# A change to a kernel

A Trainium2 kernel in raw Bass. Each change is traced through the code before it is run; then its result is given, and at the end why.

## The inputs

From the reference program:

~~~python
kernel_name = 'mk_conv_seq_d4_conv_nchw256_r2_3ae6a3'
~~~

The reference program's inputs, by name, type and shape:

~~~text
x: float32 [4, 128, 96, 96]
L0_conv_mag_w: float32 [128, 128]
L0_conv_mag_b: float32 [128]
L0_conv_phase_w: float32 [256, 256]
L0_conv_phase_b: float32 [256]
L0_conv_mag_gamma: float32 [128]
L0_conv_mag_beta: float32 [128]
L0_conv_mag_mean: float32 [128]
L0_conv_mag_var: float32 [128]
L0_conv_phase_gamma: float32 [256]
L0_conv_phase_beta: float32 [256]
L0_conv_phase_mean: float32 [256]
L0_conv_phase_var: float32 [256]
L0_conv_alpha: float32 [1]
L1_conv_cv1_w: float32 [64, 128]
L1_conv_cv1_b: float32 [64]
L1_conv_scale_w: float32 [1, 64, 1, 1]
L1_conv_in_proj_w: float32 [128, 64]
L1_conv_conv_w: float32 [64, 1, 3, 3]
L1_conv_conv_b: float32 [64]
L1_conv_x_proj_w: float32 [4, 10, 64]
L1_conv_dt_w: float32 [4, 64, 8]
L1_conv_dt_b: float32 [4, 64]
L1_conv_A_logs: float32 [256, 1]
L1_conv_Ds: float32 [256]
L1_conv_ln_g: float32 [64]
L1_conv_ln_b: float32 [64]
L1_conv_out_proj_w: float32 [64, 64]
L1_conv_cv2_w: float32 [128, 64]
L1_conv_cv2_b: float32 [128]
L2_conv_cpe1_w: float32 [128, 1, 3, 3]
L2_conv_cpe1_b: float32 [128]
L2_conv_n1_g: float32 [128]
L2_conv_n1_b: float32 [128]
L2_conv_inproj_w: float32 [128, 128]
L2_conv_inproj_b: float32 [128]
L2_conv_actproj_w: float32 [128, 128]
L2_conv_actproj_b: float32 [128]
L2_conv_dwc_w: float32 [128, 1, 3, 3]
L2_conv_dwc_b: float32 [128]
L2_conv_qk_w: float32 [128, 256]
L2_conv_qk_b: float32 [256]
L2_conv_lepe_w: float32 [128, 1, 3, 3]
L2_conv_lepe_b: float32 [128]
L2_conv_outproj_w: float32 [128, 128]
L2_conv_outproj_b: float32 [128]
L2_conv_cpe2_w: float32 [128, 1, 3, 3]
L2_conv_cpe2_b: float32 [128]
L2_conv_n2_g: float32 [128]
L2_conv_n2_b: float32 [128]
L2_conv_fc1_w: float32 [128, 512]
L2_conv_fc1_b: float32 [512]
L2_conv_fc2_w: float32 [512, 128]
L2_conv_fc2_b: float32 [128]
L3_conv_weight: float32 [128, 128, 3, 3]
~~~

## The kernel

This version passes the check below. Parts that the changes do not touch are left out, as marked.

~~~python
from contextlib import ExitStack
import numpy as np
import concourse.bass as bass
from concourse import mybir
F32 = mybir.dt.float32
BF16 = mybir.dt.bfloat16
ACT = mybir.ActivationFunctionType
ALU = mybir.AluOpType
ds = bass.ds
P = 128
CM = 64
ROWS = 8
# ... lines 13 to 18 left out
TAPS = [(0, 0), (0, -1), (0, 1), (-1, 0), (1, 0), (-1, -1), (-1, 1), (1, -1), (1, 1)]
# ... lines 20 to 30 left out
def pipelined(eng, count, stages):
    deepest = max(lag for lag, _ in stages)
    def step(t, parity, whole):
        for lag, stage in stages:
            if whole or 0 <= t - lag < count:
                stage(t - lag, (parity - lag) % 2)
    start = min(deepest + 1, count)
    pairs = (count - 1 - start) // 2
    for t in range(start):
        step(t, t % 2, False)
    if pairs >= 2:
        with eng.Fori(0, pairs, 1) as k:
            for u in range(2):
                step(2 * k + (start + u), (start + u) % 2, True)
        start += 2 * pairs
    for t in range(start, count + deepest):
        step(t, t % 2, False)
def build(nc, t, out):
    B, _, S, _ = t["x"].shape
    NB = S // ROWS
    N = S * S
    BLK = ROWS * S
    HC = HALF * S
# ... lines 54 to 56 left out
    QUARTER = BLK // 4
    def done(i, b):
        return i * NB + (b + (1 + CREDIT))
# ... lines 60 to 64 left out
    with ctx:
        def sb(name, shape, dt=F32):
            return ctx.enter_context(nc.sbuf_tensor(name, shape, dt))
        def sem(name):
            return ctx.enter_context(nc.semaphore(name))
        psum = ctx.enter_context(nc.psum_tensor("psum", [P, 8, BANK], F32))
        def pair(bank):
            return psum[:, bank:bank + 2, 0:HC]
        def rows_of(ap):
            return ap.rearrange("p a (r w) -> p a r w", w=S)
        R = [sb(f"region{k}", [P, REGION]) for k in range(4)]
        def padded(k):
            return R[k][:, 0:SP * SP].rearrange("p (h w) -> p h w", w=SP)
        def flat(k, b):
            return R[k][:, ds(BLK * b, BLK)]
        def prow(k, b, dh=0, dw=0, rows=ROWS, skip=0):
            return padded(k)[:, ds(ROWS * b + (1 + dh + skip), rows), 1 + dw:1 + dw + S]
        work = sb("work", [P, 8 * BLK])
        relu_tiles = sb("relu_tiles", [P, 2 * BLK])
        def tile(n):
            return work[:, n * BLK:(n + 1) * BLK]
        def region_tile(k, n):
            return R[k][:, n * BLK:(n + 1) * BLK]
        def halves(ap):
            return ap.rearrange("p (a c) -> p a c", a=2)
        def by_rows(ap):
            return ap.rearrange("p (a r w) -> p a r w", a=2, w=S)
        names = {}
        def mat(name, cols=P, rows=P, dt=F32):
            names[name] = sb("m_" + name, [rows, cols], dt)
            return names[name]
# ... lines 96 to 101 stand in the diff
        ph_a, ph_b, magT = mat("ph_a"), mat("ph_b"), mat("magT")
        w_xc, w_z = mat("w_xc"), mat("w_z")
        same_half = mat("same_half")
        dwl1 = mat("dwl1")
        w_dt = [mat(f"w_dt{n}") for n in range(2)]
        w_B = [mat(f"w_B{n}") for n in range(2)]
        w_C = [mat(f"w_C{n}") for n in range(2)]
        cen64 = mat("cen64")
        w_l1out = mat("w_l1out")
        convs = ("cpe1", "dwc", "lepe", "cpe2")
        diag = {c: [mat(f"{c}_{n}") for n in range(9 - CHAIN)] for c in convs}
        w_in, w_act, w_q, w_out = mat("w_in"), mat("w_act"), mat("w_q"), mat("w_out")
        w_k = mat("w_k")
        kbias = mat("kbias")
        kv, kv_rot, kmean = mat("kv"), mat("kv_rot"), mat("kmean")
        fc1 = mat("fc1", 4 * P)
        fc2 = mat("fc2", 4 * P)
        w3 = mat("w3", 9 * P, dt=BF16)
        def tapped(i, conv, b):
            return i * (4 * NB) + (b + (convs.index(conv) * NB + 1 + CREDIT))
        def termed(i, conv, b):
# ... lines 123 to 130 left out
        def col(name, n=0, rows=slice(0, P)):
            return cols[rows, at[name] + n:at[name] + n + 1]
        def tap_weight(conv, tap):
            return col("taps", 9 * convs.index(conv) + tap_column(tap))
        def chain_tap(eng, i, conv, n, k, tile_of):
            def stage(b, p):
                tgt = by_row(tile_of(p))
                eng.wait_ge(tap_done[n - 1], tapped(i, conv, b))
                eng.scalar_tensor_tensor(out=tgt, in0=prow(k, b, *TAPS[n]), scalar=tap_weight(conv, TAPS[n]), in1=tgt,
                                         op0=ALU.mult, op1=ALU.add).then_inc(tap_done[n], 1)
            return stage
        def chain_tile(conv, n, p):
            return region_tile(0, 2 * n + p) if conv == "cpe2" else tile((0, 4, 6)[n] + p)
        block_signals = []
        def signal(name, owner):
            s = sem(name)
            block_signals.append((s, owner))
            return s
        setup_loaded = sem("setup_loaded")
        late_loaded = sem("late_loaded")
# ... lines 151 to 156 stand in the diff
        l0_mm = signal("l0_mm", "p")
        l0_relu = signal("l0_relu", "a")
        l0_out = signal("l0_out", "v")
        a_mm = signal("a_mm", "p")
# ... lines 161 to 168 left out
        for d in "fr":
            c_sets.append({k: signal(f"c{d}_{k}", o) for k, o in (
                ("dt", "p"), ("B", "p"), ("C", "p"), ("abs", "a"), ("exp", "a"), ("relu", "a"), ("log", "a"), ("step", "v"),
# ... lines 172 to 178 left out
        d_log = signal("d_log", "a")
        d_rstd = signal("d_rstd", "a")
        d_norm = signal("d_norm", "v")
        d_gate = signal("d_gate", "g")
# ... lines 183 to 189 stand in the diff
        e2_conv = signal("e2_conv", "p")
        e2_sum = signal("e2_sum", "v")
        e2_v = signal("e2_v", "a")
        f1_stage = signal("f1_stage", "a")
# ... lines 194 to 203 left out
        f1_tab = [sem(f"f1_tab{n}") for n in range(2)]
        image_begun = sem("image_begun")
        kv_pe = sem("kv_pe")
        kv_vec = sem("kv_vec")
# ... lines 208 to 224 left out
        f2_tab = [sem(f"f2_tab{n}") for n in range(2)]
# ... lines 226 to 229 left out
        g_tap7 = signal("g_tap7", "v")
        g_t = signal("g_t", "v")
        g_yc = signal("g_yc", "p")
        g_sq = signal("g_sq", "a")
# ... lines 234 to 239 stand in the diff
        h_scale = signal("h_scale", "a")
        h_store = [sem(f"h_store{n}") for n in range(2)]
        borders = sem("borders")
        term_done = {n: sem(f"term_done{n}") for n in TERM_TAPS}
        tap_done = [sem(f"tap_done{n}") for n in range(CHAIN)]
        l0_steps = sem("l0_steps")
        l0_join = sem("l0_join")
        setup_steps = sem("setup_steps")
        def credit(eng, owner):
# ... lines 249 to 251 left out
            for n, s in enumerate(tap_done):
# ... lines 253 to 270 left out
        kb_row = R[1][0:1, 1792:1920]
        w3_nat = R[2][:, 0:9 * P]
        w3_T = R[2][:, 9 * P:18 * P]
        raw_in = R[3][:, 128:256]
# ... lines 275 to 281 stand in the diff
            (rhs_l1[:, 0:64], t["inprojT"][:, 0:64]), (rhs_l1[:, 64:128], t["inprojT"][:, 0:64]),
            (rhs_l1[:, 128:192], t["inprojT"][:, 64:128]), (rhs_l1[:, 192:256], t["inprojT"][:, 64:128]),
            (cv1, t["cv1_w"]), (opj2[:, 0:64], t["out_proj"]), (opj2[:, 64:128], t["out_proj"]), (cv2T, t["cv2T"]),
            (raw_in, t["inproj_w"]), (raw_act, t["actproj_w"]), (raw_fc1, t["fc1_w"]),
            (fc2[:, :].rearrange("p (j o) -> p j o", j=4), t["fc2_w"].rearrange("(j p) o -> p j o", p=P)),
            (w_q[:, :], t["qk_w"][:, 0:P]), (w_k[:, :], t["qk_w"][:, P:2 * P]),
            (w_out[:, :], t["outproj_w"]), (kb_row, t["kb_row"]), (half_ones, t["c_half"]),
# ... lines 289 to 296 left out
        for sweep in range(2):
            for half in range(2):
                for what in range(2):
                    c0 = P * (2 * sweep + what) + CM * half
                    late_loads.append((bc_r[half:half + 1, c0:c0 + CM],
                                       t["x_proj"][2 * sweep + half, RANK + what:RANK + what + 1, :]))
        def scan_tap(n):
            return (-1, n - 1) if n < 3 else (1, n - 4)
        def by_row(ap):
            return ap.rearrange("p (r w) -> p r w", w=S)
# ... lines 307 to 312 left out
        def tok_table(p, which):
            v = region_tile(3, 6 + p).rearrange("p (s n j) -> p s n j", s=2, n=NT)[:, which]
            return v.unsqueeze(3).broadcast_to((P, NT, CM, 2))
# ... lines 316 to 320 left out
            return R[1][:, :].bitcast(BF16)[:, 0:SP * SP].rearrange("p (h w) -> p h w", w=SP)
        def pad_rows(k, b, parts, up=0):
            return padded(k)[parts, ds(ROWS * b + (1 - up), ROWS), 1:1 + S].rearrange("p (a r) w -> p a r w", a=2)
# ... lines 324 to 329 stand in the diff
        pair_sum = [R[2][:, (8 + 2 * p) * QUARTER:(10 + 2 * p) * QUARTER] for p in range(2)]
        quad_sum = [quarter(12 + p) for p in range(2)]
        low_pos = [quarter(14 + p) for p in range(2)]
        low_wide = [R[2][:, (16 + 2 * p) * QUARTER:(18 + 2 * p) * QUARTER] for p in range(2)]
        high = [R[2][:, 5 * BLK + p * 9 * S:5 * BLK + (p + 1) * 9 * S].rearrange("p (r w) -> p r w", w=S)
                for p in range(2)]
        hs_pos = [R[2][:, (30 + 4 * p) * QUARTER:(34 + 4 * p) * QUARTER] for p in range(2)]
        hs_neg = [R[2][:, (38 + 4 * p) * QUARTER:(42 + 4 * p) * QUARTER] for p in range(2)]
        low_neg = [quarter(46 + p) for p in range(2)]
        out_low = R[2][:, 48 * QUARTER:50 * QUARTER]
# ... lines 340 to 381 left out
        def _(g):
            credit(g, "g")
            g.wait_ge(ready, 1)
            with g.Fori(0, B, 1) as i:
                def clear_frame(image, last=1):
# ... lines 387 to 389 left out
                    g.memset(image[:, 1:SP - last, SP - 1:SP], 0.0).then_inc(borders, 1)
# ... lines 391 to 414 left out
                def gate(b, p):
                    z = flat(1, b)[0:CM]
                    g.wait_ge(d_norm, done(i, b))
                    g.tensor_tensor(z, tile(2 + p)[0:CM], z, ALU.mult).then_inc(d_gate, 1)
                pipelined(g, NB, [(0, gate)])
                def add_term(conv, n):
                    def stage(b, p):
                        g.wait_ge(term_done[n], termed(i, conv, b))
                        g.wait_ge(tap_done[n - 1], tapped(i, conv, b))
# ... lines 424 to 442 left out
                def turned(b, p):
# ... lines 444 to 446 left out
                    g.tensor_tensor(region_tile(3, 4 + p), tile(p), region_tile(3, 2 * p), ALU.mult).then_inc(f2_qc, 1)
                    g.tensor_tensor(region_tile(3, 6 + p), tile(p), region_tile(3, 2 * p + 1), ALU.mult).then_inc(f2_qs, 1)
                def ta(b, p):
# ... lines 450 to 453 left out
                    g.tensor_tensor(tile(2 + p), tile(2 + p), flat(2, b), ALU.mult).then_inc(f2_ta, 1)
# ... lines 455 to 461 left out
        def _(a):
# ... lines 463 to 470 left out
            a.activation(col("l1_A1"), col("l1_A1"), ACT.Exp).then_inc(setup_act, 1)
            a.wait_ge(ready, 1)
            with a.Fori(0, B, 1) as i:
# ... lines 474 to 482 left out
                def silu_z(b, p):
                    a.wait_ge(a_mm, done(i, b))
                    a.activation(pad_rows(3, b, slice(CM, P), up=1), rows_of(pair(3))[CM:P], ACT.Identity,
                                 bias=col("xc_b", rows=slice(CM, P)))
                    a.activation(halves(flat(1, b)), pair(5), ACT.Silu, bias=col("z_b")).then_inc(a_act, 1)
                a.wait_ge(borders, i * 5 + 1)
                pipelined(a, NB, [(3, silu_z), (0, relus)])
                def silu_u(b, p):
# ... lines 491 to 493 left out
                    a.activation(turned.rearrange("p (a r) w -> p a r w", a=2), rows_of(pair(2 * p))[CM:P], ACT.Silu,
                                 bias=col("l1_cb", rows=slice(CM, P))).then_inc(b_act, 1)
# ... lines 496 to 504 left out
                for sweep in range(2):
                    c = c_sets[sweep]
                    def soft(b, p):
# ... lines 508 to 512 left out
                        a.activation(halves(tile(p)), pair(2 * p), ACT.Abs, bias=col(f"l1_dtb{sweep}")).then_inc(c["abs"], 1)
                        a.wait_ge(c["abs"], done(i, b))
                        a.activation(tile(p), tile(p), ACT.Exp, scale=-1.0).then_inc(c["exp"], 1)
                        a.wait_ge(c["step"], done(i, b - 2))
                        a.activation(halves(relu_tiles[:, BLK * p:BLK * (p + 1)]), pair(2 * p), ACT.Relu,
                                     bias=col(f"l1_dtb{sweep}")).then_inc(c["relu"], 1)
                        a.wait_ge(c["exp"], done(i, b))
                        a.activation(tile(p), tile(p), ACT.Ln, bias=col("one")).then_inc(c["log"], 1)
                    def decay(b, p):
                        a.wait_ge(c["step"], done(i, b))
                        a.wait_ge(c["hc" if sweep == 0 else "y"], done(i, b - 2))
                        a.activation(tile(4 + p), tile(p), ACT.Exp, scale=col(f"l1_A{sweep}")).then_inc(c["decay"], 1)
# ... lines 525 to 530 left out
                def squares(b, p):
                    a.wait_ge(d_yc, done(i, b))
                    a.wait_ge(d_norm, done(i, b - 2))
                    a.activation(halves(tile(p)), pair(2 * p), ACT.Square).then_inc(d_sq, 1)
                def root(b, p):
                    a.wait_ge(d_var, done(i, b))
                    a.activation(halves(tile(p)), pair(4), ACT.Ln, bias=col("eps")).then_inc(d_log, 1)
                    a.wait_ge(d_log, done(i, b))
                    a.activation(tile(p), tile(p), ACT.Exp, scale=-0.5).then_inc(d_rstd, 1)
                a.preload_act_table_set("natural_log_exp_and_others")
                all_done(a, i, c_sets[1]["y"])
                pipelined(a, NB, [(0, turned), (2, root), (1, squares)])
                def first_tap(conv, k, tile_of, free):
                    def stage(b, p):
                        free(b)
                        a.activation(by_row(tile_of(p)), prow(k, b), ACT.Identity, scale=tap_weight(conv, TAPS[0]),
                                     bias=col(conv + "_b")).then_inc(tap_done[0], 1)
                    return stage
                def terms(conv, k, lag, rows, used):
                    def free(b):
                        a.wait_ge(tap_done[1], tapped(i, conv, b - 2))
                        a.wait_ge(rows, done(i, following(b)))
                    return [(lag, first_tap(conv, k, lambda p: chain_tile(conv, 0, p), free))] +\
                        [(lag, term(conv, n, k, used)) for n in TERM_TAPS]
                def term(conv, n, k, used):
                    def stage(b, p):
                        if n == TERM_TAPS[-1]:
                            a.wait_ge(used, done(i, b - 2))
                        else:
                            a.wait_ge(tap_done[n + 1], tapped(i, conv, b - 2))
                        a.activation(by_row(chain_tile(conv, n, p)), prow(k, b, *TAPS[n]), ACT.Copy,
                                     scale=tap_weight(conv, TAPS[n])).then_inc(term_done[n], 1)
# ... lines 563 to 575 stand in the diff
                def silu_act(b, p):
                    a.wait_ge(e2_mm, done(i, b))
                    a.activation(halves(flat(2, b)), pair(2), ACT.Silu, bias=col("act_o")).then_inc(e2_act, 1)
                def silu_v(b, p):
                    a.wait_ge(e2_sum, done(i, b))
                    a.activation(prow(0, b), by_row(tile(2 + p)), ACT.Silu).then_inc(e2_v, 1)
                a.wait_ge(borders, i * 5 + 3)
                pipelined(a, NB, terms("dwc", 3, 3, e2_ti, e2_sum) + [(5, silu_v), (0, silu_act)])
                def stage(b, p):
                    a.wait_ge(e2_v, done(i, b))
                    a.wait_ge(f1_mm, done(i, b - 2))
                    a.activation(by_row(region_tile(3, p)), prow(0, b), ACT.Copy).then_inc(f1_stage, 1)
                def key_exp(b, p):
                    kin = token_psum(p)
                    a.wait_ge(f1_min, done(i, b))
                    a.activation(tile(2 + p), tile(2 + p), ACT.Exp).then_inc(f1_exp, 1)
# ... lines 592 to 596 left out
                def query_exp(b, p):
                    a.wait_ge(f2_q, done(i, b))
                    a.wait_ge(f2_phi, done(i, b - 2))
                    a.activation(halves(region_tile(3, 8 + p)), pair(0), ACT.Relu, scale=-1.0, bias=col("q_nb"))\
                        .then_inc(f2_min, 1)
                    a.wait_ge(f2_min, done(i, b))
                    a.activation(region_tile(3, 8 + p), region_tile(3, 8 + p), ACT.Exp, scale=-1.0).then_inc(f2_exp, 1)
                def reciprocal(b, p):
                    a.wait_ge(f2_den, done(i, b))
                    a.activation(halves(region_tile(3, 10 + p)), pair(2), ACT.Ln, bias=col("tiny")).then_inc(f2_log, 1)
                    a.wait_ge(f2_log, done(i, b))
                    a.activation(region_tile(3, 10 + p), region_tile(3, 10 + p), ACT.Exp, scale=-1.0).then_inc(f2_z, 1)
                all_done(a, i, f1_kv)
                a.preload_act_table_set("natural_log_exp_and_others")
                tap = first_tap("lepe", 0, lambda p: tile(4 + p), lambda b: a.wait_ge(f2_lepe, done(i, b - 2)))
# ... lines 612 to 625 stand in the diff
                        a.activation(halves(tile(4 + j)), pair(0), ACT.Gelu, bias=col("fc1_o", j)).then_inc(g_gelu, 1)
                    return stage
                def sign(b, p):
                    a.wait_ge(g_x3, done(i, b))
                    a.activation(signs()[:, ds(ROWS * b + 1, ROWS), 1:1 + S],
                                 flat(3, b).rearrange("p (r w) -> p r w", w=S), ACT.Sign).then_inc(g_sign, 1)
                all_done(a, i, f2_lepe, f2_sum)
                tap, first, second = terms("cpe2", 1, 0, f2_t2, g_t)
                pipelined(a, NB, [(4, gelu(0)), tap, (6, sign), (4, gelu(1)), first, second, (4, gelu(2)), (3, g_root),
                                  (4, gelu(3)), (2, g_squares)])
                def scale_out(b, p):
                    a.wait_ge(h_mm, done(i, b))
                    a.wait_ge(h_store[p], landed(i, b, p))
                    a.activation(halves(tile(p)), pair(2 * p), ACT.Copy, scale=col("w3_s")).then_inc(h_scale, 1)
                pipelined(a, NB, [(0, scale_out)])
        @block.tensor
        def _(pe):
# ... lines 643 to 654 left out
            pe.matmul(psum[:, 3, 0:1], rhs_l1[:, 0:P], col("l1_cv1b", rows=slice(0, CM)), start=True, stop=True)
            pe.matmul(psum[:, 3, 1:2], rhs_l1[:, P:2 * P], col("l1_cv1b", rows=slice(0, CM)), start=True, stop=True)
            pe.matmul(psum[:, 3, 2:3], raw_in, col("n1_b"), start=True, stop=True)
            pe.matmul(psum[:, 3, 3:4], raw_act, col("n1_b"), start=True, stop=True)
# ... lines 659 to 670 stand in the diff
            def image_rows(k, b, dh=0, dw=0):
                return lambda s: prow(k, b, dh, dw, rows=HALF, skip=HALF * s)
            def static(ap):
                return lambda s: ap[:, HC * s:HC * (s + 1)]
            def taps(conv, k, b):
                return [(d, image_rows(k, b, *tap)) for d, tap in zip(diag[conv], TAPS[CHAIN:])]
            with pe.Fori(0, B, 1) as i:
                def l0(b, p):
                    pe.wait_ge(l0_high, done(i, b))
                    pe.wait_ge(l0_relu, done(i, b - 1))
                    product(0, [(ph_a, lambda s: high[p][:, 1 + HALF * s:1 + HALF * (s + 1), :]),
                                    (ph_b, lambda s: high[p][:, HALF * s:HALF * (s + 1), :])])
                    pe.matmul(psum[:, 2, 0:QUARTER], magT[:, :], low_wide[p][:, 0::2], start=True, stop=True)\
                        .then_inc(l0_mm, 1)
                def xz(b, p):
# ... lines 686 to 688 left out
                    product(3, [(w_xc, image_rows(0, b))])
                    product(5, [(w_z, image_rows(0, b))]).then_inc(a_mm, 1)
# ... lines 691 to 697 left out
                for sweep in range(2):
                    c = c_sets[sweep]
                    def dt(b, p):
                        pe.wait_ge(c["relu"], done(i, b - 2))
                        product(2 * p, [(w_dt[sweep], flat_rows(2, sweep_block(sweep, b)))]).then_inc(c["dt"], 1)
                    def bc(b, p):
# ... lines 704 to 707 left out
                        product(4, [(w_B[sweep], flat_rows(2, sweep_block(sweep, b)))]).then_inc(c["B"], 1)
                        pe.wait_ge(c["hc"], done(i, b - 1))
                        product(6, [(w_C[sweep], flat_rows(2, sweep_block(sweep, b)))]).then_inc(c["C"], 1)
                    all_done(pe, i, b_act if sweep == 0 else c_sets[0]["relu"])
                    pipelined(pe, NB, [(0, dt), (3, bc)])
                def yc(b, p):
# ... lines 714 to 716 left out
                    product(2 * p, [(cen64, static(tile(4 + p)))]).then_inc(d_yc, 1)
                def var(b, p):
                    pe.wait_ge(d_sq, done(i, b))
                    pe.wait_ge(d_log, done(i, b - 1))
                    product(4, [(avg128, static(tile(p)))]).then_inc(d_var, 1)
                def l1_out(b, p):
                    pe.wait_ge(d_gate, done(i, b))
                    pe.wait_ge(d_out, done(i, b - 1))
                    product(6, [(w_l1out, flat_rows(1, b))]).then_inc(d_mm, 1)
                pipelined(pe, NB, [(4, l1_out), (2, var), (1, yc)])
                def convolve(b, p):
                    pe.wait_ge(e1["t"], done(i, b - 1))
                    pe.wait_ge(d_out, done(i, following(b)))
# ... lines 730 to 743 stand in the diff
                    product(0, [(w_in, flat_rows(2, b))])
                    product(2, [(w_act, flat_rows(2, b))]).then_inc(e2_mm, 1)
                def dwc(b, p):
                    pe.wait_ge(e2_ti, done(i, following(b)))
                    pe.wait_ge(e2_sum, done(i, b - 2))
                    product(4 + 2 * p, taps("dwc", 3, b)).then_inc(e2_conv, 1)
                all_done(pe, i, e1["tn"])
                pipelined(pe, NB, [(4, dwc), (0, in_act)])
                def keys(b, p):
# ... lines 753 to 756 left out
                    for n in range(NT):
                        tokens = region_tile(3, p)[:, P * n:P * (n + 1)]
                        pe.matmul(kin[:, n, 0:P], tokens, w_k[:, :], start=True, stop=True)
                        last = pe.transpose(kin[:, n, P:2 * P], tokens, ident[:, :])
                    last.then_inc(f1_mm, 1)
                def kv_sum(b, p):
# ... lines 763 to 765 left out
                    for n in range(NT):
                        first = isinstance(b, int) and b == 0 and n == 0
                        final = isinstance(b, int) and b == NB - 1 and n == NT - 1
                        last = pe.matmul(psum[:, 6, 0:2 * P], tile(4 + p)[:, P * n:P * (n + 1)], kcs(p)[:, n, :],
                                         start=first, stop=final)
                    last.then_inc(f1_kv, 1)
# ... lines 772 to 779 left out
                for n in range(NT):
                    last = pe.matmul(psum[:, 6, 300:301], tile(6)[:, P * n:P * (n + 1)], col("one"),
                                     start=(n == 0), stop=(n == NT - 1))
                last.then_inc(kv_pe, 1)
# ... lines 784 to 789 left out
                def query(b, p):
                    pe.wait_ge(f2_phi, done(i, b - 1))
                    product(0, [(w_q, image_rows(0, b))]).then_inc(f2_q, 1)
                def convolve(b, p):
                    pe.wait_ge(f2_lepe, done(i, b - 1))
                    product(6, taps("lepe", 0, b)).then_inc(f2_conv, 1)
                def attend(b, p):
# ... lines 797 to 799 left out
                    product(2, [(kmean, static(tile(p)))]).then_inc(f2_den, 1)
# ... lines 801 to 803 left out
                    product(4, [(kv, static(region_tile(3, 4 + p))), (kv_rot, static(region_tile(3, 6 + p)))])\
                        .then_inc(f2_num, 1)
                def project(b, p):
# ... lines 807 to 809 left out
                    product(2, [(w_out, static(tile(2 + p)))]).then_inc(f2_out, 1)
                pipelined(pe, NB, [(2, attend), (4, project), (0, query), (1, convolve)])
                def g_centre(b, p):
                    pe.wait_ge(g_t, done(i, b))
                    pe.wait_ge(g_tn, done(i, b - 1))
# ... lines 815 to 822 stand in the diff
                            pe.wait_ge(g_tn, done(i, b))
                        pe.wait_ge(g_gelu, steps(i, b, 4, 4 * CREDIT + j))
                        product(0, [(fc1[:, P * j:P * (j + 1)], flat_rows(2, b))]).then_inc(g_fc1, 1)
                    return stage
                def down(j):
                    def stage(b, p):
                        if j == 0:
                            pe.wait_ge(g_x3, done(i, b - 1))
                        pe.wait_ge(g_gelu, steps(i, b, 4, 4 * CREDIT + j + 1))
                        for s in range(2):
                            last = pe.matmul(psum[:, 4 + s, 0:HC], fc2[:, P * j:P * (j + 1)], static(tile(4 + j))(s),
                                             start=(j == 0), stop=(j == 3))
                        if j == 3:
# ... lines 836 to 842 stand in the diff
                    for s in range(2):
                        for n, (dh, dw) in enumerate(TAPS):
                            k = tap_column((dh, dw))
                            last = pe.matmul(psum[:, 2 * p + s, 0:HC], w3[:, P * k:P * (k + 1)],
                                             signs()[:, ds(ROWS * b + (1 + dh + HALF * s), HALF), 1 + dw:1 + dw + S],
                                             start=(n == 0), stop=(n == 8))
                    last.then_inc(h_mm, 1)
# ... lines 850 to 852 left out
        def _(v):
# ... lines 854 to 872 left out
            for name, root_name in (("mag", "root"), ("ph", "root2")):
                link(v.reciprocal(col(root_name), col(root_name)))
                link(v.tensor_tensor(col(name + "_s"), col(name + "_gamma"), col(root_name), ALU.mult))
                link(v.tensor_tensor(col(name + "_o"), col(name + "_b"), col(name + "_mean"), ALU.subtract))
                link(v.tensor_tensor(col(name + "_o"), col(name + "_o"), col(name + "_s"), ALU.mult))
                link(v.tensor_tensor(col(name + "_o"), col(name + "_o"), col(name + "_beta"), ALU.add))
                link(v.tensor_scalar(col(name + "_ns"), col(name + "_s"), -1.0, None, ALU.mult))
                link(v.tensor_scalar(col(name + "_no"), col(name + "_o"), -1.0, None, ALU.mult))
            v.tensor_scalar(col("nalpha"), col("alpha"), -1.0, None, ALU.mult)
            for n in range(2):
                v.tensor_scalar(col(f"l1_A{n}"), col(f"l1_A{n}"), -1.0, None, ALU.mult)
            v.tensor_scalar(col("w3_s"), col("w3_s"), 1.0 / (9 * P), None, ALU.mult)
            v.tensor_scalar(col("q_b1"), col("q_b"), 1.0, None, ALU.add)
            v.tensor_scalar(col("q_nb"), col("q_b"), -1.0, None, ALU.mult)
            for conv in ("cpe1", "cpe2"):
                v.tensor_scalar(tap_weight(conv, (0, 0)), tap_weight(conv, (0, 0)), 1.0, None, ALU.add)
            link(v.reduce_sum(col("Dsum"), cols[:, at["l1_D"]:at["l1_D"] + 4], mybir.AxisListType.X))
            for conv in convs:
                for d, tap in zip(diag[conv], TAPS[CHAIN:]):
                    v.tensor_scalar(d[:, :], ident[:, :], tap_weight(conv, tap), None, ALU.mult)
# ... lines 893 to 899 stand in the diff
            v.tensor_scalar(w_l1out[:, :], psum[:, 0, 256:384], col("l1_gb"), None, ALU.mult)
            v.tensor_copy(kbias[:, :], psum[:, 0, 384:512])
            for n in range(2):
                v.tensor_copy(w_dt[n][:, :], psum[:, 1, P * n:P * (n + 1)])
                v.tensor_copy(w_B[n][:, :], psum[:, 2, 2 * P * n:2 * P * n + P])
                v.tensor_copy(w_C[n][:, :], psum[:, 2, 2 * P * n + P:2 * P * (n + 1)])
            v.tensor_copy(col("xc_b"), psum[:, 3, 0:1])
            v.tensor_copy(col("z_b"), psum[:, 3, 1:2])
# ... lines 908 to 913 stand in the diff
                def split(b, p):
                    xr = x_tile[p].rearrange("p (r w) -> p r w", w=S)
                    pairs = pair_sum[p].rearrange("p (r w) -> p r w", w=S // 2)
                    quads = quad_sum[p].rearrange("p (r w) -> p r w", w=S // 2)
                    wide = low_wide[p].rearrange("p (r w e) -> p r w e", w=S // 2, e=2)
                    wrows = low_wide[p].rearrange("p (r w) -> p r w", w=S)
# ... lines 920 to 922 left out
                    v.tensor_tensor(quads, pairs[:, 0::2, :], pairs[:, 1::2, :], ALU.add).then_inc(l0_steps, 1)
                    v.wait_ge(l0_steps, steps(i, b, 3, 2))
                    v.wait_ge(l0_mm, done(i, b - 2))
                    v.tensor_scalar(wide, quads.unsqueeze(3).broadcast_to((P, HALF, S // 2, 2)), 0.25, None, ALU.mult)\
                        .then_inc(l0_steps, 1)
                    v.wait_ge(l0_steps, steps(i, b, 3, 3))
                    v.tensor_tensor(high[p][:, 1:1 + ROWS, :].rearrange("p (r e) w -> p r e w", e=2),
                                    xr.rearrange("p (r e) w -> p r e w", e=2),
                                    wrows.unsqueeze(2).broadcast_to((P, HALF, 2, S)), ALU.subtract)
                    v.tensor_tensor(high[p][:, 0, :], xr[:, ROWS - 1, :], wrows[:, HALF - 1, :], ALU.subtract)\
                        .then_inc(l0_high, 1)
                def join(b, p):
                    lows = low_pos[p].rearrange("p (r w) -> p r w", w=S // 2)
                    v.wait_ge(l0_relu, done(i, b))
                    v.scalar_tensor_tensor(out=low_pos[p], in0=low_neg[p], scalar=col("nalpha"), in1=low_pos[p],
                                           op0=ALU.mult, op1=ALU.add).then_inc(l0_join, 1)
                    v.scalar_tensor_tensor(out=hs_pos[p], in0=hs_neg[p], scalar=col("nalpha"), in1=hs_pos[p],
                                           op0=ALU.mult, op1=ALU.add).then_inc(l0_join, 1)
                    v.wait_ge(l0_join, steps(i, b, 3, 1))
                    v.tensor_copy(out_low.rearrange("p (r w e) -> p r w e", w=S // 2, e=2),
                                  lows.unsqueeze(3).broadcast_to((P, HALF, S // 2, 2))).then_inc(l0_join, 1)
# ... lines 944 to 948 left out
                def xc(b, p):
                    v.wait_ge(a_mm, done(i, b))
                    v.tensor_scalar(pad_rows(3, b, slice(0, CM)), rows_of(pair(3))[0:CM],
                                    col("xc_b", rows=slice(0, CM)), None, ALU.add).then_inc(a_xc, 1)
                pipelined(v, NB, [(4, xc), (0, split), (2, join)])
                def scan_tap_stage(n):
                    def stage(b, p):
# ... lines 956 to 959 left out
                        v.scalar_tensor_tensor(out=by_row(tile(6 + p)) if n == 4 else sofar,
                                               in0=prow(3, b, *scan_tap(n)), scalar=col("l1taps", n), in1=sofar,
                                               op0=ALU.mult, op1=ALU.add).then_inc(b_taps[n - 1], 1)
                    return stage
                pipelined(v, NB, [(2, scan_tap_stage(n)) for n in (2, 3, 4)])
                for sweep in range(2):
                    c = c_sets[sweep]
                    edge = BLK - 1 if sweep == 0 else 0
                    def step_size(b, p):
                        v.wait_ge(c["log"], done(i, b))
                        v.wait_ge(c["relu"], done(i, b))
                        v.tensor_tensor(tile(p), tile(p), relu_tiles[:, BLK * p:BLK * (p + 1)], ALU.add).then_inc(c["step"], 1)
                    def input_term(b, p):
                        v.wait_ge(c["du"], done(i, b))
                        v.wait_ge(c["B"], done(i, b))
                        v.tensor_tensor(halves(tile(2 + p)), halves(tile(2 + p)), pair(4), ALU.mult).then_inc(c["bu"], 1)
                    def scan(b, p):
# ... lines 977 to 981 left out
                        v.tensor_tensor_scan(way(tile(6 + p)), way(tile(4 + p)), way(tile(2 + p)), initial=start,
                                             op0=ALU.mult, op1=ALU.add).then_inc(c["h"], 1)
                    def outputs(b, p):
# ... lines 985 to 987 left out
                        v.tensor_tensor(halves(y), halves(tile(6 + p)), pair(6), ALU.mult).then_inc(c["hc"], 1)
                    pipelined(v, NB, [(3, input_term), (3, scan), (3, outputs), (1, step_size)])
                def rows(b, p):
                    v.wait_ge(d_yc, done(i, b - 2))
                    v.scalar_tensor_tensor(out=tile(4 + p)[0:CM], in0=flat(2, b)[0:CM], scalar=col("Dsum", rows=slice(0, CM)),
                                           in1=flat(3, b)[0:CM], op0=ALU.mult, op1=ALU.add).then_inc(d_rows, 1)
                def normalise(b, p):
                    v.wait_ge(d_rstd, done(i, b))
                    v.wait_ge(d_gate, done(i, b - 2))
                    v.tensor_tensor(halves(tile(2 + p)), halves(tile(p)), pair(2 * p), ALU.mult).then_inc(d_norm, 1)
                def residual(b, p):
                    v.wait_ge(d_mm, done(i, b))
                    for s in range(2):
                        x = prow(0, b, rows=HALF, skip=HALF * s)
                        last = v.scalar_tensor_tensor(out=x, in0=pair(6)[:, s].rearrange("p (r w) -> p r w", w=S),
                                                      scalar=col("cv2_b"), in1=x, op0=ALU.add, op1=ALU.add)
                    last.then_inc(d_out, 1)
                all_done(v, i, c_sets[1]["y"])
                pipelined(v, NB, [(5, residual), (3, normalise), (0, rows)])
                def add_taps(b, p):
                    v.wait_ge(tap_done[-1], tapped(i, "cpe1", b))
                    v.wait_ge(e1["conv"], done(i, b))
# ... lines 1010 to 1017 stand in the diff
                def ti(b, p):
                    v.wait_ge(e2_mm, done(i, b))
                    v.tensor_scalar(prow(3, b).rearrange("p (a r) w -> p a r w", a=2), rows_of(pair(0)), col("in_o"),
                                    None, ALU.add).then_inc(e2_ti, 1)
                def add_taps(b, p):
# ... lines 1023 to 1025 left out
                    v.tensor_tensor(halves(tile(2 + p)), halves(chain_tile("dwc", 2, p)), pair(4 + 2 * p), ALU.add)\
# ... lines 1027 to 1029 left out
                def key_in(b, p):
# ... lines 1031 to 1034 left out
                    v.tensor_tensor(by_tile(tile(p)), token_psum(p)[:, :, 0:P],
                                    kbias[:, :].unsqueeze(1).broadcast_to((P, NT, P)), ALU.add).then_inc(f1_bias, 1)
# ... lines 1037 to 1044 left out
                def key_turned(b, p):
# ... lines 1046 to 1048 left out
                    for which, given in enumerate((f1_kc, f1_ks)):
                        v.tensor_tensor(by_pairs(kcs(p)[:, :, P * which:P * (which + 1)]), by_pairs(by_tile(tile(p))),
                                        tok_table(p, which), ALU.mult).then_inc(given, 1)
# ... lines 1052 to 1059 left out
                v.scalar_tensor_tensor(out=kv[:, :], in0=psum[:, 0, 0:P], scalar=1.0 / N, in1=headmask[:, :],
                                       op0=ALU.mult, op1=ALU.mult).then_inc(kv_vec, 1)
                v.wait_ge(kv_pe, i * 3 + 3)
                v.tensor_copy(kv_rot[:, :], psum[:, 1, 0:P]).then_inc(kv_vec, 1)
                def add_taps(b, p):
# ... lines 1065 to 1067 left out
                    v.tensor_tensor(halves(tile(6 + p)), halves(tile(4 + p)), pair(6), ALU.add).then_inc(f2_lepe, 1)
                def query_phi(b, p):
# ... lines 1070 to 1072 left out
                    v.scalar_tensor_tensor(out=halves(tile(p)), in0=pair(0), scalar=col("q_b1"),
                                           in1=halves(region_tile(3, 8 + p)), op0=ALU.add, op1=ALU.max).then_inc(f2_phi, 1)
                def attention(b, p):
# ... lines 1076 to 1078 left out
                    v.tensor_tensor(halves(tile(2 + p)), halves(region_tile(3, 10 + p)), pair(4), ALU.mult)\
                        .then_inc(f2_nz, 1)
                def residual2(b, p):
                    v.wait_ge(f2_out, done(i, b))
                    for s in range(2):
                        x = prow(1, b, rows=HALF, skip=HALF * s)
                        last = v.scalar_tensor_tensor(out=x, in0=pair(2)[:, s].rearrange("p (r w) -> p r w", w=S),
                                                      scalar=col("out_b"), in1=x, op0=ALU.add, op1=ALU.add)
                    last.then_inc(f2_t2, 1)
# ... lines 1088 to 1090 left out
                def tap_7(b, p):
                    acc = by_row(chain_tile("cpe2", 2, p))
                    v.wait_ge(tap_done[-1], tapped(i, "cpe2", b))
                    v.scalar_tensor_tensor(out=acc, in0=prow(1, b, *TAPS[7]), scalar=tap_weight("cpe2", TAPS[7]), in1=acc,
                                           op0=ALU.mult, op1=ALU.add).then_inc(g_tap7, 1)
                def tap_8(b, p):
                    v.wait_ge(g_tap7, done(i, b))
                    v.scalar_tensor_tensor(out=by_row(flat(3, b)), in0=prow(1, b, *TAPS[8]),
# ... lines 1099 to 1106 stand in the diff
                                           in1=halves(flat(3, b)), op0=ALU.add, op1=ALU.add).then_inc(g_x3, 1)
                taps = [chain_tap(v, i, "cpe2", tap, 1, lambda p: chain_tile("cpe2", 2, p)) for tap in VECTOR_TAPS]
                pipelined(v, NB, [(1, taps[0]), (1, taps[1]), (5, x3), (1, taps[2]), (1, taps[3]), (1, tap_7), (1, tap_8),
                                  (3, g_normalise)])
def constants(S):
    f = np.float32
    c, d = np.arange(P)[:, None], np.arange(P)[None, :]
    eye = (c == d).astype(f)
    same_half = (c % CM == d % CM).astype(f)
    cen64 = same_half - f(1 / CM)
    rot = np.zeros((P, P), f)
    rot[0::2, 1::2][np.arange(P // 2), np.arange(P // 2)] = -1
    rot[1::2, 0::2][np.arange(P // 2), np.arange(P // 2)] = 1
    half = np.zeros((2, P), f)
# ... lines 1121 to 1127 stand in the diff
    ang = np.concatenate([np.broadcast_to(at[:, None, :], (S, S, k)), np.broadcast_to(at[None, :, :], (S, S, k))], -1)
    nb, blk = S // ROWS, ROWS * S
    ang = ang.reshape(nb, blk, 2 * k)
    cs = np.stack([np.cos(ang), np.sin(ang)]).astype(f)
    tok = cs.reshape(2, nb, blk // P, P, 2 * k).transpose(1, 3, 0, 2, 4).reshape(nb, P, blk)
    ch = np.repeat(cs, 2, axis=3).transpose(1, 3, 0, 2).reshape(nb, P, 2 * blk)
    out["tab_tok"], out["tab_ch"] = np.ascontiguousarray(tok), np.ascontiguousarray(ch)
    return out
def layout(x):
    g = {k: np.asarray(v) for k, v in x.items()}
# ... lines 1138 to 1184 left out
~~~

## The check

Each version is built for the chip and then run in the instruction-level simulator with its race detector on. The run must end, and the outputs must be finite and agree with the reference within bounds. A version can fail by a data race, a semaphore race, a deadlock, NaN or inf, wrong values, a read of memory that it has not written, or a refusal by the build. The simulator fills memory that was never written with NaN and refuses most reads of bytes that still belong to an earlier tile.

## Change 1, to the kernel above

~~~diff
--- before.py
+++ after.py
@@ -96,6 +96,7 @@
         ident = mat("ident")
         cen128 = mat("cen128")
         avg128 = mat("avg128")
+        pick32 = mat("pick32")
         headmask = mat("headmask")
         rot = mat("rot")
         rotT = mat("rotT")
@@ -151,6 +152,7 @@
         setup_vec = sem("setup_vec")
         setup_act = sem("setup_act")
         setup_pe = sem("setup_pe")
+        scaled = sem("scaled")
         ready = sem("ready")
         x_in = [sem(f"x_in{n}") for n in range(2)]
         l0_high = signal("l0_high", "v")
@@ -183,7 +185,7 @@
         d_mm = signal("d_mm", "p")
         d_out = signal("d_out", "v")
         e1 = {k: signal(f"e1_{k}", o) for k, o in (
-            ("conv", "p"), ("t", "v"), ("yc", "p"), ("sq", "a"), ("var", "p"), ("log", "a"), ("rstd", "a"), ("tn", "v"))}
+            ("conv", "p"), ("t", "v"), ("yc", "p"), ("sq", "a"), ("var", "p"), ("log", "a"), ("rstd", "a"), ("spread", "p"), ("tn", "v"))}
         e2_mm = signal("e2_mm", "p")
         e2_ti = signal("e2_ti", "v")
         e2_act = signal("e2_act", "a")
@@ -234,6 +236,7 @@
         g_var = signal("g_var", "p")
         g_log = signal("g_log", "a")
         g_rstd = signal("g_rstd", "a")
+        g_spread = signal("g_spread", "p")
         g_tn = signal("g_tn", "v")
         g_sign = signal("g_sign", "a")
         h_mm = signal("h_mm", "p")
@@ -275,7 +278,7 @@
         raw_act = R[3][:, 256:384]
         raw_fc1 = R[3][:, 384:896]
         loads = [
-            (ident[:, :], t["c_ident"]), (cen128[:, :], t["c_cen128"]), (avg128[:, :], t["c_avg128"]),
+            (ident[:, :], t["c_ident"]), (cen128[:, :], t["c_cen128"]), (avg128[:, :], t["c_avg128"]), (pick32[:, :], t["c_pick32"]),
             (headmask[:, :], t["c_headmask"]), (rot[:, :], t["c_rot"]), (rotT[:, :], t["c_rotT"]),
             (cen64[:, :], t["c_cen64"]), (same_half[:, :], t["c_e2"]),
             (ph_a[:, :], t["ph_aT"]), (ph_b[:, :], t["ph_bT"]), (magT[:, :], t["magT"]),
@@ -324,6 +327,8 @@
         def token_psum(p):
             v = psum[:, 3 * p:3 * p + 3, :].rearrange("p a c -> p (a c)")[:, 0:NT * 2 * P]
             return v.rearrange("p (n c) -> p n c", c=2 * P)
+        def rstd(p):
+            return relu_tiles[:, p * QUARTER:(p + 1) * QUARTER]
         def quarter(n):
             return R[2][:, n * QUARTER:(n + 1) * QUARTER]
         x_tile = [region_tile(2, p) for p in range(2)]
@@ -563,13 +568,14 @@
                     return stage
                 def squares(b, p):
                     a.wait_ge(e1["yc"], done(i, b))
-                    a.wait_ge(e1["tn"], done(i, b - 2))
-                    a.activation(halves(tile(2 + p)), pair(2 + 2 * p), ACT.Square).then_inc(e1["sq"], 1)
+                    a.wait_ge(e1["var"], done(i, b - 2))
+                    a.activation(halves(tile(2 + p)), pair(2), ACT.Square).then_inc(e1["sq"], 1)
                 def root(b, p):
                     a.wait_ge(e1["var"], done(i, b))
-                    a.activation(halves(tile(2 + p)), pair(6), ACT.Ln, bias=col("eps")).then_inc(e1["log"], 1)
+                    a.wait_ge(e1["spread"], done(i, b - 2))
+                    a.activation(rstd(p), psum[:, 6 + p, QUARTER:2 * QUARTER], ACT.Ln, bias=col("eps")).then_inc(e1["log"], 1)
                     a.wait_ge(e1["log"], done(i, b))
-                    a.activation(tile(2 + p), tile(2 + p), ACT.Exp, scale=-0.5).then_inc(e1["rstd"], 1)
+                    a.activation(rstd(p), rstd(p), ACT.Exp, scale=-0.5).then_inc(e1["rstd"], 1)
                 all_done(a, i, d_gate)
                 a.preload_act_table_set("natural_log_exp_and_others")
                 pipelined(a, NB, terms("cpe1", 0, 0, d_out, e1["t"]) + [(3, squares), (4, root)])
@@ -612,14 +618,15 @@
                 pipelined(a, NB, [(0, tap), (2, reciprocal), (0, query_exp)])
                 def g_squares(b, p):
                     a.wait_ge(g_yc, done(i, b))
-                    a.wait_ge(g_tn, done(i, b - 2))
+                    a.wait_ge(g_var, done(i, b - 2))
                     a.activation(halves(tile(2 + p)), pair(2), ACT.Square).then_inc(g_sq, 1)
                 def g_root(b, p):
                     a.preload_act_table_set("natural_log_exp_and_others")
                     a.wait_ge(g_var, done(i, b))
-                    a.activation(halves(tile(2 + p)), pair(6), ACT.Ln, bias=col("eps")).then_inc(g_log, 1)
+                    a.wait_ge(g_spread, done(i, b - 2))
+                    a.activation(rstd(p), psum[:, 6 + p, QUARTER:2 * QUARTER], ACT.Ln, bias=col("eps")).then_inc(g_log, 1)
                     a.wait_ge(g_log, done(i, b))
-                    a.activation(tile(2 + p), tile(2 + p), ACT.Exp, scale=-0.5).then_inc(g_rstd, 1)
+                    a.activation(rstd(p), rstd(p), ACT.Exp, scale=-0.5).then_inc(g_rstd, 1)
                 def gelu(j):
                     def stage(b, p):
                         a.wait_ge(g_fc1, steps(i, b, 4, 4 * CREDIT + j + 1))
@@ -659,12 +666,26 @@
             for j in range(4):
                 last = pe.matmul(psum[:, 3, 4 + j:5 + j], raw_fc1[:, P * j:P * (j + 1)], col("n2_b"), start=True, stop=True)
             last.then_inc(setup_pe, 1)
+            pe.wait_ge(scaled, 1)
+            pe.matmul(psum[:, 4, 0:P], cen128[:, :], w_in[:, :], start=True, stop=True)
+            pe.matmul(psum[:, 4, P:2 * P], cen128[:, :], w_act[:, :], start=True, stop=True)
+            pe.matmul(psum[:, 5, :], cen128[:, :], fc1[:, :], start=True, stop=True).then_inc(setup_pe, 1)
             pe.wait_ge(ready, 1)
             def product(bank, terms):
                 for s in range(2):
                     for n, (weights, moving) in enumerate(terms):
                         last = pe.matmul(psum[:, bank + s, 0:HC], weights[:, :], moving(s),
                                          start=(n == 0), stop=(n == len(terms) - 1))
+                return last
+            def variance(bank, squares):
+                for j in range(4):
+                    last = pe.matmul(psum[32 * j:32 * j + 32, bank, QUARTER:2 * QUARTER], avg128[:, 0:32],
+                                     squares[:, QUARTER * j:QUARTER * (j + 1)], start=True, stop=True)
+                return last
+            def spread(banks, rows):
+                for j, bank in enumerate(banks):
+                    last = pe.matmul(psum[:, bank, 0:QUARTER], pick32[32 * j:32 * j + 32, :],
+                                     rows[32 * j:32 * j + 32, :], start=True, stop=True)
                 return last
             def flat_rows(k, b):
                 return lambda s: R[k][:, ds(BLK * b + HC * s, HC)]
@@ -730,14 +751,18 @@
                     product(0, taps("cpe1", 0, b)).then_inc(e1["conv"], 1)
                 def centre(b, p):
                     pe.wait_ge(e1["t"], done(i, b))
-                    pe.wait_ge(e1["tn"], done(i, b - 2))
-                    product(2 + 2 * p, [(cen128, image_rows(1, b))]).then_inc(e1["yc"], 1)
+                    pe.wait_ge(e1["sq"], done(i, b - 1))
+                    product(2, [(cen128, image_rows(1, b))]).then_inc(e1["yc"], 1)
                 def var(b, p):
                     pe.wait_ge(e1["sq"], done(i, b))
-                    pe.wait_ge(e1["log"], done(i, b - 1))
-                    product(6, [(avg128, static(tile(2 + p)))]).then_inc(e1["var"], 1)
+                    pe.wait_ge(e1["log"], done(i, b - 2))
+                    variance(6 + p, tile(2 + p)).then_inc(e1["var"], 1)
+                def spread_rstd(b, p):
+                    pe.wait_ge(e1["rstd"], done(i, b))
+                    pe.wait_ge(e1["tn"], done(i, b - 1))
+                    spread((4, 5, 6, 7), rstd(p)).then_inc(e1["spread"], 1)
                 all_done(pe, i, d_norm)
-                pipelined(pe, NB, [(3, centre), (4, var), (1, convolve)])
+                pipelined(pe, NB, [(3, centre), (4, var), (1, convolve), (4, spread_rstd)])
                 def in_act(b, p):
                     pe.wait_ge(e2_ti, done(i, b - 1))
                     pe.wait_ge(e2_act, done(i, b - 1))
@@ -815,8 +840,12 @@
                     product(2, [(cen128, flat_rows(3, b))]).then_inc(g_yc, 1)
                 def g_variance(b, p):
                     pe.wait_ge(g_sq, done(i, b))
-                    pe.wait_ge(g_log, done(i, b - 1))
-                    product(6, [(avg128, static(tile(2 + p)))]).then_inc(g_var, 1)
+                    pe.wait_ge(g_log, done(i, b - 2))
+                    variance(6 + p, tile(2 + p)).then_inc(g_var, 1)
+                def g_spread_rstd(b, p):
+                    pe.wait_ge(g_rstd, done(i, b))
+                    pe.wait_ge(g_tn, done(i, b - 1))
+                    spread((2, 3, 6, 7), rstd(p)).then_inc(g_spread, 1)
                 def up(j):
                     def stage(b, p):
                         if j == 0:
@@ -836,7 +865,7 @@
                             last.then_inc(g_fc2, 1)
                     return stage
                 pipelined(pe, NB, [(4, up(0)), (5, down(3)), (4, up(1)), (4, down(0)), (4, up(2)), (4, down(1)),
-                                   (3, g_variance), (4, up(3)), (4, down(2)), (2, g_centre)])
+                                   (3, g_variance), (4, up(3)), (4, down(2)), (3, g_spread_rstd), (2, g_centre)])
                 def l3(b, p):
                     pe.wait_ge(g_sign, done(i, following(b)))
                     pe.wait_ge(h_scale, done(i, b - 2))
@@ -893,7 +922,7 @@
             v.tensor_scalar(dwl1[:, :], same_half[:, :], col("l1taps", 5), None, ALU.mult)
             v.tensor_scalar(w_in[:, :], raw_in, col("n1_g"), None, ALU.mult)
             v.tensor_scalar(w_act[:, :], raw_act, col("n1_g"), None, ALU.mult)
-            v.tensor_scalar(fc1[:, :], raw_fc1, col("n2_g"), None, ALU.mult)
+            v.tensor_scalar(fc1[:, :], raw_fc1, col("n2_g"), None, ALU.mult).then_inc(scaled, 1)
             v.wait_ge(setup_pe, 1)
             v.tensor_copy(w_xc[:, :], psum[:, 0, 0:128])
             v.tensor_copy(w_z[:, :], psum[:, 0, 128:256])
@@ -908,6 +937,10 @@
             v.tensor_tensor(col("in_o"), psum[:, 3, 2:3], col("in_b"), ALU.add)
             v.tensor_tensor(col("act_o"), psum[:, 3, 3:4], col("act_b"), ALU.add)
             v.tensor_tensor(cols[:, at["fc1_o"]:at["fc1_o"] + 4], psum[:, 3, 4:8], cols[:, at["fc1_b"]:at["fc1_b"] + 4], ALU.add)
+            v.wait_ge(setup_pe, 2)
+            v.tensor_copy(w_in[:, :], psum[:, 4, 0:P])
+            v.tensor_copy(w_act[:, :], psum[:, 4, P:2 * P])
+            v.tensor_copy(fc1[:, :], psum[:, 5, :])
             link(v.memset(R[0][:, :], 0.0))
             v.sem_inc(ready, 1)
             with v.Fori(0, B, 1) as i:
@@ -1010,8 +1043,10 @@
                     v.tensor_tensor(prow(1, b).rearrange("p (a r) w -> p a r w", a=2), by_rows(chain_tile("cpe1", 2, p)),
                                     rows_of(pair(0)), ALU.add).then_inc(e1["t"], 1)
                 def normalise(b, p):
-                    v.wait_ge(e1["rstd"], done(i, b))
-                    v.tensor_tensor(halves(flat(2, b)), halves(tile(2 + p)), pair(2 + 2 * p), ALU.mult)\
+                    v.wait_ge(e1["spread"], done(i, b))
+                    v.tensor_tensor(flat(2, b).rearrange("p (q r w) -> p q r w", q=4, w=S),
+                                    prow(1, b).rearrange("p (q r) w -> p q r w", q=4),
+                                    psum[:, 4:8, 0:QUARTER].rearrange("p q (r w) -> p q r w", w=S), ALU.mult)\
                         .then_inc(e1["tn"], 1)
                 taps = [chain_tap(v, i, "cpe1", tap, 0, lambda p: chain_tile("cpe1", 2, p)) for tap in VECTOR_TAPS]
                 pipelined(v, NB, [(5, normalise), (2, add_taps)] + [(1, tap) for tap in taps])
@@ -1099,8 +1134,10 @@
                                            scalar=tap_weight("cpe2", TAPS[8]), in1=by_row(chain_tile("cpe2", 2, p)),
                                            op0=ALU.mult, op1=ALU.add).then_inc(g_t, 1)
                 def g_normalise(b, p):
-                    v.wait_ge(g_rstd, done(i, b))
-                    v.tensor_tensor(halves(flat(2, b)), halves(tile(2 + p)), pair(2), ALU.mult).then_inc(g_tn, 1)
+                    v.wait_ge(g_spread, done(i, b))
+                    quads = lambda ap: ap.rearrange("p (g a c) -> p g a c", g=2, a=2)
+                    wide = psum.rearrange("p (g a) c -> p g a c", g=2)[:, :, 2:4, 0:QUARTER]
+                    v.tensor_tensor(quads(flat(2, b)), quads(flat(3, b)), wide, ALU.mult).then_inc(g_tn, 1)
                 def x3(b, p):
                     v.wait_ge(g_fc2, done(i, b))
                     v.scalar_tensor_tensor(out=halves(flat(3, b)), in0=pair(4), scalar=col("fc2_b"),
@@ -1121,7 +1158,7 @@
     half[0, :CM], half[1, CM:] = 1, 1
     out = {"c_ident": eye, "c_cen128": eye - f(1 / P), "c_avg128": np.full((P, P), 1 / P, f),
            "c_headmask": (c // (P // HEADS) == d // (P // HEADS)).astype(f), "c_rot": rot, "c_rotT": rot.T.copy(),
-           "c_cen64": cen64, "c_e2": same_half, "c_half": half}
+           "c_cen64": cen64, "c_pick32": np.broadcast_to(c % 32 == 0, (P, P)).astype(f), "c_e2": same_half, "c_half": half}
     k = P // 4
     theta = f(1) / (f(10000.0) ** (np.arange(k, dtype=f) / f(k))).astype(f)
     at = (np.arange(S, dtype=f)[:, None] * theta).astype(f)
~~~

### Trace

**1. Hunks in order.**
- `pick32`: a new [128,128] fp32 matrix.
- `scaled`: a new plain semaphore.
- `e1["spread"]` and `g_spread`: new signals owned by PE.
- A load of `c_pick32` is added to `loads`.
- `rstd(p)`: `relu_tiles` columns `p*QUARTER:(p+1)*QUARTER`.
- ACT `squares`/`root` (e1): Square reads `pair(2)`. Ln reads bank `6+p`, columns QUARTER:2·QUARTER, into `rstd(p)`. Waits change.
- ACT `g_squares`/`g_root`: the same reshaping.
- PE setup: waits on `scaled`, three matmuls into banks 4, 4, 5, a second `setup_pe` increment. New helpers `variance` and `spread`.
- PE e1: `centre` into banks 2,3, `var` into bank `6+p`, `spread_rstd` into banks 4,5,6,7 at lag 4.
- PE g: `g_variance` into `6+p`, `g_spread_rstd` into banks 2,3,6,7 at lag 3.
- DVE setup: `scaled` rides on the `fc1` scaling; copies from banks 4,5 follow `setup_pe>=2`.
- DVE `normalise` reads banks 4..7 and `prow(1,b)`. `g_normalise` reads banks 2,3,6,7 and `flat(3,b)`.
- Constant `c_pick32`.

**2. Operands and values.** `variance` writes partitions `32j:32j+32` from a [128,32] stationary operand. `spread` slices both operands at partition `32j` and sends each row tile to its own bank. All start partitions are 0/32/64/96, which matches the tile-position rule in the Trainium skill, "TensorE: Matmul & The Clock Gate". Columns 2·QUARTER = HC fit a bank, since `pair` already uses `0:HC`.

`pick32` has ones on rows 0,32,64,96, so bank j receives the row `32j` of `rstd` on all 128 partitions, which is the value for quarter j. Centring moves into the weights: `cen128` is symmetric, so `cen128.T @ w_in` applied to t·rstd equals w_in applied to the centred t·rstd only if the gamma scaling sits inside, and it does, since `w_in` is scaled first. Each `tensor_tensor` has one PSUM input. `rearrange` on the bare `psum` handle depends on the builder and is left open.

**3. Setup, `scaled`.** Does PE read `w_in` and `w_act` after they are written? The increment rides on the last of three DVE instructions, and the DVE queue is strict FIFO. The copies back wait on `setup_pe>=2`, raised by the third matmul; matmuls complete in program order. Whether the load count that `setup_loaded` must reach follows `len(loads)` lies in lines left out.

**4. e1, banks 2,3.** `centre(b)` writes after `e1["sq"]` of b−1, the only reader now. `squares(b)` reads after `yc(b)`. `squares(b)` overwrites `tile(2+p)` after `var(b-2)`, its last reader. `root(b)` overwrites `rstd(p)` after `spread(b-2)`. These four pairs are each closed by the quoted wait.

**5. e1, banks 6,7, PE program.** At step t PE issues `centre(t-3)`, `var(t-4)`, `convolve(t-1)`, `spread_rstd(t-4)`. For blocks: `var(0)` bank 6, `spread(0)` banks 4–7, `var(1)` bank 7, `spread(1)`, `var(2)` bank 6, and so on to the last block.

`spread(b)` waits `rstd(b)`, which follows `log(b)`, so Ln of block b has left bank `6+p`; Ln of b−1 came earlier on ACT. It also waits `tn(b-1)`, so the previous DVE read is over. The next Ln, b+1, needs `var(b+1)`, which completes after `spread(b)`. Spread against ACT and against the earlier `normalise` is ordered.

**6. e1, `normalise(b)` against block b+1.** `normalise(b)` waits only on `e1["spread"]` of b and then reads `psum[:, 4:8, 0:QUARTER]` on all 128 partitions. What holds `var(b+1)` away from that read? Its waits are `sq(b+1)` and `log(b-1)`. Between `spread(b)` and `var(b+1)` PE issues `centre(b+2)`, which waits `e1["t"]` of b+2 and `sq(b+1)`.

DVE order at step t is `normalise(t-5)`, `add_taps(t-2)`, taps. `add_taps(b+2)` runs at step b+4; `normalise(b)` runs at step b+5. So `t(b+2)` is raised before `normalise(b)` and says nothing of it. `squares(b+1)` waits `yc(b+1)` and `var(b-1)`; its ACT neighbours at step b+4 are the terms of block b+4, which wait `tap_done` and `e1["t"]` of b+2, the latter from DVE step b+4. The old `tn` waits in `centre` and `squares` were removed.

Trip b=0: `spread(0)` completes. DVE, having finished step 4, starts `normalise(0)` and reads bank 7, columns 0:QUARTER. PE issues `centre(2)`, whose waits `t(2)` and `sq(1)` can already hold, then `var(1)` writes bank 7, columns QUARTER:2·QUARTER, all four quadrants. ACT `root(1)` then reads bank 7 after `var(1)` and `spread(-1)`, again with no `tn(0)` in its history. The first wait on `tn(0)` is in `spread_rstd(1)`, which comes after `var(1)`. Trip b=1 repeats this on bank 6 with `var(2)`, and so does every block up to NB−2.

The bytes are disjoint. The Trainium skill, "PSUM — Partial Sum Buffer", states that two engines on one bank and quadrant collide even at disjoint columns, and that PSUM must be guarded by bank and quadrant, not by address. A PE write and an ACT read of bank `6+p` are therefore unordered against a DVE read of the same bank. Both sides are released by the same event, `spread(b)`, so real overlap in time is likely as well.

**7. e1 progress.** `spread(b)` needs `root(b)` at ACT step b+4. Ahead of it stand the terms of b+4, which need `t(b+2)` from DVE step b+4. That step opens with `normalise(b-1)`, needing `spread(b-1)`, already issued. `squares(b+1)` needs `centre(b+1)`, issued at PE step b+4 ahead of `spread(b)`. `add_taps(b+2)` needs `conv(b+2)` from PE step b+3. Negative indices are met by the credit of each signal's owner. No cycle forms.

**8. g phase.** PE step t: `up0(t-4)`, ..., `g_variance(t-3)`, ..., `g_spread_rstd(t-3)`, `g_centre(t-2)`. Here `g_centre(b+1)` follows `spread(b)` and waits `g_tn` of b, so banks 2,3 are overwritten only after `g_normalise(b)`. `g_variance(b+1)` comes later on PE and inherits that order, and `g_root(b+1)` waits on `g_var`. `spread(b)` overwrites banks 2,3 after `rstd(b)`, which follows `g_var(b)` and so `g_sq(b)`. The conflict of step 6 is closed here by `pe.wait_ge(g_tn, done(i, b - 1))` in `g_centre`.

Progress: `root(b)` at ACT step b+3 follows `gelu(2)` of b−1, whose `up(2)` precedes `g_variance(b)` on PE; `g_normalise(b)` at DVE step b+3 follows `x3(b-2)`, whose `down(3)` is early in PE step b+3. The chain advances.

**9. Phase edges.** `in_act` follows `all_done(pe, i, e1["tn"])`, covering banks 4–7. `relu_tiles` was last read by `step_size` in the scan phase, before `d_gate`, which ACT awaits ahead of e1.

**10. Weighing.** Values, operand placement and progress hold on the printed lines. The fault that is present on every schedule is the missing order between `normalise(b)` reading banks 6,7 and `var(b+1)`/`root(b+1)` using bank `6+p`, first met at b=0 on bank 7 in the cpe1 phase. A build refusal over `psum.rearrange` or the tiled fp32 matmuls is possible but not shown. The expected failure is a PSUM bank conflict reported as a data race; a pass would require the detector to judge by bytes alone.

Verdict before the run: it fails with a data race (chance of passing: 27 in 100).

### Result

The version failed with a data race.

~~~text
PsumBankConflict: PSUM bank conflict (core 0): DVE READ(psum) and the earlier PE WRITE(psum) both use PSUM bank 7, partitions 0-31, and nothing orders them: the earlier instruction is PE instruction #425 and engine DVE is only synchronized with PE instructions through #422.
Prior Instruction I-4015 :  PE Matmult wait:S[e1_log]>=R[PE_tmp_4012] out=[dt.float32@psum_set+3776:[[4096, 32], [1, 192]]] in=[dt.float32@work_set+2304:[[6144, 128], [1, 192]], dt.float32@m_avg128_set:[[128, 128], [1, 32]]] start_tensor_calc=True stop_tensor_calc=True tile_size=(128, 32) tile_position=(0, 0) 
Current Instruction I-7143 : DVE TensorTensor wait:S[e1_spread]>=R[DVE_tmp_6217] out=[dt.float32@region2_set:[[9604, 128], [1, 768]]] in=[dt.float32@region1_set+99:[[9604, 128], [98, 8], [1, 96]], dt.float32@psum_set+2048:[[4096, 128], [512, 4], [1, 192]]] op=AluOpType.mult  update:S[e1_tn]++1
~~~

## Trying a fix

Step 6 found this: DVE's `normalise(b)` reads bank 7 knowing PE only through #422, while PE #425 is a `variance` matmul of `var(b+1)`, unordered with it. PE must wait for `e1["tn"]` of b before `var(b+1)`; that also orders the Ln of `root(b+1)`.

~~~diff
--- before.py
+++ after.py
@@ -757,4 +757,5 @@
                     pe.wait_ge(e1["sq"], done(i, b))
                     pe.wait_ge(e1["log"], done(i, b - 2))
+                    pe.wait_ge(e1["tn"], done(i, b - 1))
                     variance(6 + p, tile(2 + p)).then_inc(e1["var"], 1)
                 def spread_rstd(b, p):
~~~

`var(b+1)` now follows the read of banks 4 to 7, and `root(b+1)` inherits that through `e1["var"]`. The risk is a cycle: `normalise(b)` opens DVE step b+5 and needs `spread(b)` from PE step b+4, before `var(b+1)`; the taps ahead of it need earlier ACT and PE steps. None forms. The g phase has its wait in `g_centre`. Left-out lines and values that no run has yet reached remain the doubt. Chance of passing: 87 in 100.

The patched version passed the check.

The run ends with correct outputs and without a report, so the added wait closes the fault in the simulator; the patched version was not run on a chip. It cures the fault and adds no more order than the bank layout needs. It gives up the overlap of `var(b+1)` with `normalise(b)`. Putting back the old `tn` wait in `centre` alone would miss the last block, since no `centre` of a block NB exists.

## Why change 1 failed

The deciding rule comes from the Trainium skill, "PSUM — Partial Sum Buffer", and agrees with the message: two engines on one bank and quadrant at the same time collide even at disjoint columns, with status 1004 and mostly wrong reads, so a chip can give wrong values too whenever the two overlap.

Before the change the variance went to `pair(6)` and `normalise` read only banks 2 to 5, so these two never shared a bank.

The trace in hindsight. Step 6 decided it, with the right pair: `var(b+1)` writing bank `6+p` against `normalise(b)` reading banks 4 to 7. One part of step 6, repeated in step 10, is false: it calls the ACT Ln read in `root(b+1)` unordered against `normalise(b)`, from b=0 on. ACT issues the terms of b+5 ahead of `root(b+1)`, and the last of them waits `e1["t"]` of b+3, which DVE raises after `normalise(b)`. The chain is missing only in the last steps, where no terms remain; there the wait added to `var` supplies the order through `e1["var"]`.

The pass also settles the open doubts of steps 2 and 3: the build accepted `psum.rearrange` and the tiled matmuls, and setup completed. Step 3's load count and step 7's credit for negative indices rested on left-out lines. Step 8's clearing of the g phase agrees with the pass of the patched version, which leaves that phase as the change wrote it.

To carry over. When a change makes two engines use one PSUM bank and quadrant, for example by packing a matmul output into spare columns of a bank that another engine reads, check across all pipeline blocks, the last ones included, that a wait chain orders their accesses, reads against reads too. Disjoint columns give no protection.
